# A change to a kernel

A Trainium2 kernel in Tile for eight cores. Each change is traced through the code before it is run; then its result is given, and at the end why.

## The inputs

From the reference program:

~~~python
kernel_name = 'mk_prb_d1_jaxref_r8_639fe7'
~~~

The reference program's inputs, by name, type and shape, before any split over the cores:

~~~text
L0_attn_x: bfloat16 [32, 256, 128]
L0_attn_W_el: bfloat16 [128, 24]
L0_attn_b_el: bfloat16 [24]
L0_attn_W_le: bfloat16 [24, 128]
L0_attn_b_le: bfloat16 [128]
L0_ffn_router_w: bfloat16 [8, 128]
L0_ffn_w1: bfloat16 [8, 512, 128]
L0_ffn_b1: bfloat16 [8, 512]
L0_ffn_w2: bfloat16 [8, 128, 512]
L0_ffn_b2: bfloat16 [8, 128]
~~~

## The kernel

This version passes the check below.

~~~python
import numpy as np
import ml_dtypes
import concourse.bass as bass
from concourse import mybir
from concourse.libnrt import (
    TRN2_NUM_CORES_PER_NODE,
    PhysicalAddress,
    get_dma_mask_from_physical,
    logical_to_physical_core_id,
)
F32 = mybir.dt.float32
BF16 = mybir.dt.bfloat16
ALU = mybir.AluOpType
ACTF = mybir.ActivationFunctionType
AX = mybir.AxisListType
ENG = mybir.EngineType
P = 128
NC = 8
E = 8
J = 8
CHUNKS = [(0, 4), (4, 2), (6, 2)]
LAG = 5
AHEAD = 4
U = 3
C = 128
NODE = TRN2_NUM_CORES_PER_NODE
_A = np.array([[1, 1, 1, 0, 1, 1, 1, 0, 0, 0, 1, 1], [1, 1, 0, 1, 1, 1, 0, 0, 0, 1, 1, 0], [1, 0, 1, 1, 1, 0, 0, 0, 1, 1, 0, 1], [0, 1, 1, 1, 0, 0, 0, 1, 1, 0, 1, 1], [0, 0, 0, 0, 1, 1, 1, 1, 1, 1, 1, 1], [1, 1, 1, 1, 0, 0, 0, 0, 0, 0, 0, 0], [0, 0, 0, 0, 1, 1, 1, 1, 0, 0, 0, 0], [1, 1, 0, 0, 1, 1, 0, 0, 1, 1, 0, 0], [1, 0, 1, 0, 1, 0, 1, 0, 1, 0, 1, 0], [0, 1, 0, 1, 0, 1, 0, 1, 0, 1, 0, 1], [1, 0, 0, 1, 1, 0, 0, 1, 1, 0, 0, 1], [0, 1, 1, 0, 0, 1, 1, 0, 0, 1, 1, 0]], dtype=np.float32)
def input_shard_spec():
    return {}
def _const_f32():
    out = np.zeros((128, 117), np.float64)
    ka = np.abs(np.fft.fftfreq(128)).astype(np.float32).astype(np.float64) + 1e-8
    out[:, 0] = -0.5 * ka
    out[:, 1] = -0.1 * ka * ka
    out[:, 2] = np.pi - ka
    out[:, 3] = np.pi / 2 + ka
    lx = np.log(np.array([2.0, 4.0, 8.0, 16.0, 32.0]))
    n = 5.0
    den = n * np.sum(lx * lx) - np.sum(lx) ** 2
    out[:, 4:9] = -(n * lx - np.sum(lx)) / den
    out[:, 9:17] = np.arange(8)
    for g in range(4):
        out[g:96:4, 17 + g] = 1.0
    for j in range(8):
        out[j:64:8, 21 + j] = 1.0
    flat = np.arange(8)[None, :] * 128 + np.arange(128)[:, None]
    for i, size in enumerate((4, 16, 64, 256, 1024)):
        out[:, 29 + 8 * i : 37 + 8 * i] = (flat < size) / size
        out[:, 69 + 8 * i : 77 + 8 * i] = flat < size
    out[:8, 109:117] = np.eye(8)
    return out.astype(np.float32)
def _const_cas():
    k = np.arange(128)
    ang = 2 * np.pi * np.outer(k, k) / 128
    cas = np.cos(ang) + np.sin(ang)
    return np.concatenate([cas, cas - cas[:, 0:1]], axis=1).astype(np.float32)
def _const_bf16():
    out = np.zeros((128, 3, 128), np.float32)
    out[:, 0, :] = np.eye(128)
    H = np.concatenate([_A.T, np.eye(12, dtype=np.float32)], axis=1)
    for g in range(4):
        for jj in range(12):
            for i in range(24):
                out[i * 4 + g, 1, jj * 4 + g] = H[jj, i]
            for i in range(12):
                out[jj * 4 + g, 2, i * 4 + g] = 1.0
    return out.astype(ml_dtypes.bfloat16)
def kernel(tc, ins, outs):
    nc = tc.nc
    ins = {k: v[tuple(slice(None) for _ in v.shape)] for k, v in ins.items()}
    x = ins["L0_attn_x"]
    w_el, b_el = ins["L0_attn_W_el"], ins["L0_attn_b_el"]
    w_le, b_le = ins["L0_attn_W_le"], ins["L0_attn_b_le"]
    rw, w1, b1 = ins["L0_ffn_router_w"], ins["L0_ffn_w1"], ins["L0_ffn_b1"]
    w2, b2 = ins["L0_ffn_w2"], ins["L0_ffn_b2"]
    out = outs[0][:, :, :]
    cf_d = nc.inline_tensor(_const_f32(), "ecc_cf")
    cs_d = nc.inline_tensor(_const_cas(), "ecc_cas")
    cb_d = nc.inline_tensor(_const_bf16(), "ecc_cb")
    v = nc.vector
    a = nc.scalar
    import contextlib
    with contextlib.ExitStack() as st:
        const = st.enter_context(tc.tile_pool(name="const", bufs=1))
        work = st.enter_context(tc.tile_pool(name="work", bufs=1))
        hpool = st.enter_context(tc.tile_pool(name="hpool", bufs=12))
        xpool = st.enter_context(tc.tile_pool(name="xpool", bufs=4))
        dram = st.enter_context(tc.tile_pool(name="dram", bufs=1, space=bass.MemoryType.DRAM))
        ph = st.enter_context(tc.tile_pool(name="ph", bufs=4, space=bass.MemoryType.PSUM))
        py = st.enter_context(tc.tile_pool(name="py", bufs=2, space=bass.MemoryType.PSUM))
        pm = st.enter_context(tc.tile_pool(name="pm", bufs=2, space=bass.MemoryType.PSUM))
        st.enter_context(tc.manual_schedule(engines={ENG.PE, ENG.DVE, ENG.Activation, ENG.Pool, ENG.SP}))
        def misc(shape, dt):
            return pm.tile(shape, dt, tag="m", name="m")
        xh = work.tile([8, C], BF16, name="xh")
        cf = const.tile([P, 117], F32, name="cf")
        cas = const.tile([P, 256], F32, name="cas")
        cb = const.tile([P, 3, P], BF16, name="cb")
        W1n = work.tile([P, E, 4, C], BF16, name="w1n")
        W2n = work.tile([P, E, 512], BF16, name="w2n")
        W1p = [work.tile([P, 4, C], BF16, name=f"w1p{e}") for e in range(E)]
        w1v = w1.rearrange("e (p k) c -> p e k c", k=4)
        w2v = w2.rearrange("e c f -> c e f")
        b1b = const.tile([P, E, 4], BF16, name="b1b")
        rwT = const.tile([P, E], BF16, name="rwT")
        wel = const.tile([P, 24], BF16, name="wel")
        bel = const.tile([1, 24], BF16, name="bel")
        ble = const.tile([1, C], BF16, name="ble")
        wle = const.tile([P, C], BF16, name="wle")
        b2r = const.tile([64, C], BF16, name="b2r")
        x_core = x.flatten_outer_dims().rearrange("(r t) c -> r t c", r=NC)
        xa = work.tile([P, 4, C], BF16, name="xa")
        xb = work.tile([P, 2, 2, C], BF16, name="xb")
        xs = [xa[:], xb[:, 0], xb[:, 1]]
        xtile = lambda j: xa[:, j, :] if j < 4 else xb[:, (j - 4) // 2, j % 2, :]
        with nc.allow_non_contiguous_dma(reason="small strided loads"):
            a.dma_start(out=cb[:], in_=cb_d[:, :, :])
            a.dma_start(out=W1n[:, 0], in_=w1v[:, 0])
            pid = nc.sync.partition_id()
            nc.sync.dma_start(
                out=xa[:], in_=x_core[bass.ds(pid, 1), 0:512, :].rearrange("r (p j) c -> (r p) j c", j=4)
            )
            nc.sync.dma_start(
                out=xb[:], in_=x_core[bass.ds(pid, 1), 512:1024, :].rearrange("r (h p j) c -> p (r h) j c", h=2, j=2)
            )
            a.dma_start(out=W2n[:, 0], in_=w2v[:, 0])
            a.dma_start(out=b1b[:], in_=b1.rearrange("e (p k) -> p e k", k=4))
            nc.sync.dma_start(out=rwT[:], in_=rw.rearrange("e c -> c e"))
            nc.sync.dma_start(out=cf[:], in_=cf_d[:, :])
            for e0, e1 in ((1, 2), (2, 4), (4, 6), (6, 8)):
                nc.sync.dma_start(out=W1n[:, e0:e1], in_=w1v[:, e0:e1])
                nc.sync.dma_start(out=W2n[:, e0:e1], in_=w2v[:, e0:e1])
            nc.sync.dma_start(out=cas[:], in_=cs_d[:, :])
            nc.gpsimd.dma_start(out=xh[:], in_=x[0, 0:8, :])
            nc.gpsimd.dma_start(out=wel[:], in_=w_el[:, :])
            nc.gpsimd.dma_start(out=bel[:], in_=b_el.unsqueeze(0))
            nc.gpsimd.dma_start(out=ble[:], in_=b_le.unsqueeze(0))
            nc.gpsimd.memset(wle[:], 0.0)
            nc.gpsimd.dma_start(out=wle[0:96, :], in_=w_le.unsqueeze(1).broadcast_to([24, 4, C]))
            nc.gpsimd.dma_start(out=b2r[:], in_=b2.unsqueeze(1).broadcast_to([E, 8, C]))
        ident = cb[:, 0, :]
        ones_f = const.tile([P, P], F32, name="ones_f")
        ones_b = const.tile([P, P], BF16, name="ones_b")
        epsT = const.tile([P, 1], F32, name="epsT")
        XN = work.tile([P, J, C], BF16, name="XN")
        v.memset(ones_b[:], 1.0)
        v.memset(epsT[:], 1e-5)
        v.memset(XN[:, :, 0:1], 1.0)
        v.memset(ones_f[:], 1.0)
        a.preload_act_table_set("natural_log_exp_and_others")
        warm = ph.tile([P, 512], F32, name="h", tag="h")
        for i in range(24):
            nc.tensor.matmul(warm[:, 0:128], lhsT=ones_b[:], rhs=ones_b[:], start=True, stop=True)
        load = {"s": 0.0, "v": 0.0}
        done = set()
        def pick(cs, cv, first=None):
            k = first if first and "G" not in done else "s" if load["s"] + cs <= load["v"] + cv else "v"
            load[k] += cs if k == "s" else cv
            return k
        def copy(dst, src, k):
            if k == "s":
                a.copy(dst, src)
            else:
                v.tensor_copy(dst, src)
        W1T, W2T = {}, {}
        def shift_w(e, eng):
            eng.tensor_tensor(out=W1p[e][:, :, 1:C], in0=W1n[:, e, :, 1:C],
                              in1=W1n[:, e, :, 0:1].broadcast_to([P, 4, C - 1]), op=ALU.subtract)
            eng.tensor_copy(W1p[e][:, :, 0:1], b1b[:, e, :].unsqueeze(2))
        def transposes(t, o, src):
            for k in range(4):
                nc.tensor.transpose(t[:, o + k, :], src(k), ident)
        def prep_w(e):
            t = misc([P, 8, P], BF16)
            transposes(t, 4, lambda k: W2n[:, e, :].rearrange("c (p k) -> c k p", k=4)[:, k, :])
            transposes(t, 0, lambda k: W1p[e][:, k, :])
            wt = work.tile([P, 8, P], BF16, name=f"wt{e}")
            copy(wt[:], t[:], pick(0.9, 0.6, "v"))
            W1T[e], W2T[e] = wt[:, 0:4, :], wt[:, 4:8, :]
        mv = work.tile([P, J, 2], F32, name="mv")
        rstd = work.tile([P, J], F32, name="rstd")
        xnTh = [work.tile([P, 512], BF16, name=f"xnT{h}") for h in range(2)]
        xTh = [work.tile([P, 512], BF16, name=f"xT{h}") for h in range(2)]
        xnT = [xnTh[0][:], xnTh[1][:, 0:256], xnTh[1][:, 256:512]]
        st6 = work.tile([P, J + 1, 6], F32, name="st6")
        mvh = work.tile([8, 2], F32, name="mvh")
        rh = work.tile([8, 1], F32, name="rh")
        s8 = work.tile([8, C], F32, name="s8")
        def raw_transpose(h):
            t = misc([P, 4, P], BF16)
            transposes(t, 0, lambda k: xtile(4 * h + k))
            return t
        def stats(js):
            for j in js:
                v.bn_stats(st6[:, j, :], xtile(j))
            for j in js:
                v.bn_aggr(mv[:, j, :], st6[:, j, :])
        def rs(dst, var, eps):
            a.activation(dst, var, ACTF.Ln, bias=eps, scale=1.0)
            a.activation(dst, dst, ACTF.Exp, scale=-0.5)
        def normalize(j):
            v.tensor_scalar(out=XN[:, j, 1:C], in0=xtile(j)[:, 1:C], scalar1=mv[:, j, 0:1],
                            scalar2=rstd[:, j : j + 1], op0=ALU.subtract, op1=ALU.mult)
        B = [P, J, E]
        rt = misc([P, 72], F32)
        flat = lambda t: t[:].rearrange("p j t -> p (j t)")
        tr = ph.tile([P, 4, P], BF16, name="h", tag="h")
        transposes(tr, 0, lambda k: xtile(k))
        a.copy(xTh[0][:], flat(tr))
        shift_w(0, v)
        stats(range(4))
        tw = ph.tile([P, 8, P], BF16, name="h", tag="h")
        wt0 = work.tile([P, 8, P], BF16, name="wt0")
        W1T[0], W2T[0] = wt0[:, 0:4, :], wt0[:, 4:8, :]
        transposes(tw, 4, lambda k: W2n[:, 0, :].rearrange("c (p k) -> c k p", k=4)[:, k, :])
        transposes(tw, 0, lambda k: W1p[0][:, k, :])
        rs(rstd[:, 0:4], mv[:, 0:4, 1], epsT[:])
        a.copy(wt0[:], tw[:])
        v.bn_stats(st6[0:8, J, :], xh[:])
        v.bn_stats(st6[:, 4, :], xtile(4))
        v.bn_aggr(mvh[:], st6[0:8, J, :])
        v.bn_aggr(mv[:, 4, :], st6[:, 4, :])
        tr1 = ph.tile([P, 4, P], BF16, name="h", tag="h")
        transposes(tr1, 0, lambda k: xtile(4 + k))
        for e in range(1, E):
            shift_w(e, nc.gpsimd)
        tn = misc([P, 4, P], BF16)
        warm = ph.tile([P, 512], F32, name="h", tag="h")
        nc.tensor.matmul(rt[:, 64:72], lhsT=ones_b[:], rhs=rwT[:], start=True, stop=True)
        for j in range(4):
            nc.tensor.matmul(rt[:, 8 * j : 8 * j + 8], lhsT=xTh[0][:, j * P : j * P + P], rhs=rwT[:], start=True, stop=True)
        for i in range(8):
            nc.tensor.matmul(warm[:, 0:128], lhsT=ones_b[:], rhs=ones_b[:], start=True, stop=True)
        for j in range(4):
            normalize(j)
            nc.tensor.transpose(tn[:, j, :], XN[:, j, :], ident)
        a.copy(xnTh[0][:], flat(tn))
        v.tensor_copy(xTh[1][:], flat(tr1))
        for j in range(4):
            nc.tensor.matmul(rt[:, 32 + 8 * j : 40 + 8 * j], lhsT=xTh[1][:, j * P : j * P + P], rhs=rwT[:], start=True, stop=True)
        stats((5, 6, 7))
        rs(rstd[:, 4:8], mv[:, 4:8, 1], epsT[:])
        rs(rh[:], mvh[:, 1:2], epsT[0:8, :])
        acc = work.tile([P, J, C], F32, name="acc")
        ob = [work.tile([P, n, C], BF16, name=f"ob{c}") for c, (_, n) in enumerate(CHUNKS)]
        G = work.tile(B, F32, name="G")
        GT = work.tile([64, P], BF16, name="GT")
        gd = dram.tile([E, J * P], BF16, name="gd")
        gBh = [work.tile([P, E - U, 512], BF16, name=f"gB{h}") for h in range(2)]
        gB = [gBh[0][:], gBh[1][:, :, 0:256], gBh[1][:, :, 256:512]]
        Cm = work.tile([P, P], BF16, name="Cm")
        CWg = work.tile([P, 4, P], BF16, name="CWg")
        welf = const.tile([P, 24], F32, name="welf")
        corr = work.tile([P, 256], BF16, name="corr")
        wlg = const.tile([P, 4, C], BF16, name="wlg")
        b2g = const.tile([64, J, C], BF16, name="b2g")
        nc.gpsimd.memset(CWg[:], 0.0)
        nc.gpsimd.tensor_copy(welf[:], wel[:])
        nc.gpsimd.tensor_tensor(out=wlg[:], in0=wle[:].unsqueeze(1).broadcast_to([P, 4, C]),
                                in1=cf[:, 17:21].unsqueeze(2).broadcast_to([P, 4, C]), op=ALU.mult)
        nc.gpsimd.tensor_tensor(out=b2g[:], in0=b2r[:].unsqueeze(1).broadcast_to([64, J, C]),
                                in1=cf[0:64, 21:29].unsqueeze(2).broadcast_to([64, J, C]), op=ALU.mult)
        def second_half():
            t = misc([P, 4, P], BF16)
            for j in range(4, 8):
                normalize(j)
                nc.tensor.transpose(t[:, j - 4, :], XN[:, j, :], ident)
                yield 0.23
            v.tensor_copy(xnTh[1][:], t[:].rearrange("p j t -> p (j t)"))
            done.add("xn1")
            yield 0.33
        def router():
            L = work.tile(B, F32, name="L")
            S = work.tile([P, J], F32, name="S")
            T1 = work.tile(B, F32, name="T1")
            OH = work.tile(B, F32, name="OH")
            EX = work.tile(B, F32, name="EX")
            Z = work.tile([P, J], F32, name="Z")
            M8 = work.tile(B, F32, name="M8")
            IX = work.tile(B, mybir.dt.uint16, name="IX")
            bj = lambda t: t.unsqueeze(1).broadcast_to(B)
            be = lambda t: t.unsqueeze(2).broadcast_to(B)
            v.tensor_tensor(out=T1[:], in0=bj(rt[:, 64:72]), in1=be(mv[:, :, 0]), op=ALU.mult)
            yield 0.26
            v.tensor_tensor(out=L[:], in0=rt[:, 0:64].rearrange("p (j e) -> p j e", e=E), in1=T1[:], op=ALU.subtract)
            yield 0.26
            for j in range(J):
                v.max(M8[:, j, :], L[:, j, :])
            yield 0.6
            v.tensor_tensor(out=T1[:], in0=L[:], in1=be(M8[:, :, 0]), op=ALU.subtract)
            for j in range(J):
                v.max_index(IX[:, j, :], M8[:, j, :], L[:, j, :])
                if j == 3:
                    v.tensor_tensor(out=T1[:], in0=T1[:], in1=be(rstd[:]), op=ALU.mult)
            a.activation(EX[:], T1[:], ACTF.Exp)
            yield 1.2
            v.tensor_tensor(out=OH[:], in0=bj(cf[:, 9:17]), in1=be(IX[:, :, 0]), op=ALU.is_equal)
            v.tensor_tensor(out=L[:], in0=bj(cf[:, 9:17]), in1=be(IX[:, :, 1]), op=ALU.is_equal)
            v.tensor_reduce(out=Z[:], in_=EX[:], axis=AX.X, op=ALU.add)
            v.tensor_tensor(out=OH[:], in0=OH[:], in1=L[:], op=ALU.add)
            yield 0.6
            v.tensor_tensor(out=EX[:], in0=EX[:], in1=OH[:], op=ALU.mult)
            yield 0.26
            v.tensor_reduce(out=S[:], in_=EX[:], axis=AX.X, op=ALU.add)
            yield 0.26
            v.scalar_tensor_tensor(out=S[:], in0=Z[:], scalar=1e-9, in1=S[:], op0=ALU.mult, op1=ALU.add)
            yield 0.2
            v.reciprocal(S[:], S[:])
            yield 0.25
            v.tensor_tensor(out=G[:], in0=EX[:], in1=be(S[:]), op=ALU.mult)
            gb = work.tile([P, E, J], BF16, name="gb")
            v.tensor_copy(gb[:], G[:].rearrange("p j e -> p e j"))
            done.add("G")
            yield 0.5
            yield 0.3
            t2 = misc([64, P], BF16)
            nc.tensor.transpose(t2[:], gb[:].rearrange("p e j -> p (e j)"), ident)
            v.tensor_copy(GT[:], t2[:])
            nc.sync.dma_start(out=gd[:].rearrange("e (j p) -> (e j) p", j=J), in_=GT[:])
            for e0, e1 in ((U, U + 1), (U + 1, E)):
                for h in range(2):
                    nc.sync.dma_start(out=gBh[h][:, e0 - U : e1 - U, :],
                                      in_=gd[e0:e1, h * 512 : h * 512 + 512].unsqueeze(0).broadcast_to([P, e1 - e0, 512]))
            yield 0.3
        def fractal():
            D5 = [P, 5, 8]
            b5 = lambda t: t.unsqueeze(1).broadcast_to(D5)
            sT = work.tile([P, 8], F32, name="sT")
            pr = work.tile(D5, F32, name="pr")
            mean = work.tile([P, 5], F32, name="mean")
            ly = work.tile([P, 5], F32, name="ly")
            D = work.tile([P, 1], F32, name="D")
            wd = work.tile([P, 1], F32, name="wd")
            ar = work.tile([P, 2], F32, name="ar")
            v.tensor_scalar(out=s8[:], in0=xh[:], scalar1=mvh[:, 0:1], scalar2=rh[:], op0=ALU.subtract, op1=ALU.mult)
            yield 0.5
            t = misc([P, 512], F32)
            nc.tensor.matmul(t[:, 0:8], lhsT=s8[:], rhs=cf[0:8, 109:117], start=True, stop=True)
            v.tensor_copy(sT[:], t[:, 0:8])
            yield 0.26
            v.tensor_tensor(out=pr[:], in0=b5(sT[:]), in1=cf[:, 29:69].rearrange("p (i r) -> p i r", r=8), op=ALU.mult)
            yield 0.5
            nc.tensor.matmul(t[:, 64:104], lhsT=ones_f[:], rhs=pr[:].rearrange("p i r -> p (i r)"), start=True, stop=True)
            yield 0.2
            v.tensor_reduce(out=mean[:], in_=t[:, 64:104].rearrange("p (i r) -> p i r", r=8), axis=AX.X, op=ALU.add)
            yield 0.26
            v.tensor_tensor(out=pr[:], in0=b5(sT[:]), in1=mean[:].unsqueeze(2).broadcast_to(D5), op=ALU.is_gt)
            yield 0.26
            v.tensor_tensor(out=pr[:], in0=pr[:], in1=cf[:, 69:109].rearrange("p (i r) -> p i r", r=8), op=ALU.mult)
            yield 0.5
            nc.tensor.matmul(t[:, 128:168], lhsT=ones_f[:], rhs=pr[:].rearrange("p i r -> p (i r)"), start=True, stop=True)
            yield 0.2
            v.tensor_reduce(out=ly[:], in_=t[:, 128:168].rearrange("p (i r) -> p i r", r=8), axis=AX.X, op=ALU.add)
            yield 0.2
            v.tensor_scalar_max(ly[:], ly[:], 1.0)
            yield 0.2
            a.activation(ly[:], ly[:], ACTF.Ln)
            yield 0.5
            v.tensor_tensor(out=ly[:], in0=ly[:], in1=cf[:, 4:9], op=ALU.mult)
            yield 0.2
            v.tensor_reduce(out=D[:], in_=ly[:], axis=AX.X, op=ALU.add)
            yield 0.2
            v.tensor_scalar(out=D[:], in0=D[:], scalar1=1.0, scalar2=2.0, op0=ALU.max, op1=ALU.min)
            yield 0.2
            v.tensor_scalar(out=wd[:], in0=D[:], scalar1=0.2, scalar2=1.0, op0=ALU.mult, op1=ALU.add)
            v.scalar_tensor_tensor(out=ar[:], in0=cf[:, 0:2], scalar=D[:], in1=cf[:, 2:4], op0=ALU.mult, op1=ALU.add)
            yield 0.26
            v.tensor_tensor(out=wd[:], in0=wd[:], in1=D[:], op=ALU.mult)
            yield 0.2
            v.tensor_scalar(out=ar[:], in0=ar[:], scalar1=wd[:], scalar2=None, op0=ALU.subtract)
            yield 0.2
            a.activation(ar[:], ar[:], ACTF.Sin)
            load["s"] += 1.3
            nc.tensor.matmul(t[:, 256:280], lhsT=cas[:, 0:128], rhs=welf[:], start=True, stop=True)
            yield 1.5
            f = work.tile([P, 1], F32, name="f")
            v.tensor_tensor(out=f[:], in0=ar[:, 0:1], in1=ar[:, 1:2], op=ALU.mult)
            yield 0.2
            vv = work.tile([P, 24], F32, name="vv")
            v.tensor_scalar(out=vv[:], in0=t[:, 256:280], scalar1=f[:], scalar2=1.0 / 128, op0=ALU.mult, op1=ALU.mult)
            cs = work.tile([P, P], F32, name="cs")
            v.tensor_scalar(out=cs[:], in0=cas[:, 0:128], scalar1=f[:], scalar2=1.0 / 128, op0=ALU.mult, op1=ALU.mult)
            yield 0.6
            t4 = misc([P, 160], F32)
            nc.tensor.matmul(t4[:, 128:152], lhsT=cas[:, 128:256], rhs=vv[:], start=True, stop=False)
            nc.tensor.matmul(t4[:, 128:152], lhsT=ident[0:1, :], rhs=bel[:], start=False, stop=True)
            nc.tensor.matmul(t4[:, 0:128], lhsT=cas[:, 128:256], rhs=cs[:], start=True, stop=False)
            nc.tensor.matmul(t4[:, 0:128], lhsT=ident[0:1, :], rhs=ble[:], start=False, stop=True)
            yield 0.4
            for g in range(4):
                v.tensor_copy(CWg[:, g, g:96:4], t4[:, 128:152])
            v.tensor_copy(Cm[:], t4[:, 0:128])
            yield 0.6
        def golay():
            t = misc([P, 512], F32)
            parts = [xnTh[g // 2][:, (g % 2) * 256 : (g % 2) * 256 + 256] for g in range(4)]
            for g in range(4):
                nc.tensor.matmul(t[:, 0:256], lhsT=CWg[:, g, :], rhs=parts[g], start=(g == 0), stop=(g == 3))
            yield 0.8
            bits = work.tile([P, 256], BF16, name="bits")
            v.tensor_scalar(out=bits[:], in0=t[:, 0:256], scalar1=0.0, scalar2=None, op0=ALU.is_gt)
            yield 0.6
            nc.tensor.matmul(t[:, 256:512], lhsT=cb[:, 1, :], rhs=bits[:], start=True, stop=True)
            yield 0.5
            syn = work.tile([P, 256], BF16, name="syn")
            v.tensor_scalar(out=syn[:], in0=t[:, 256:512], scalar1=0.5, scalar2=None, op0=ALU.is_gt)
            yield 0.6
            t3 = misc([P, 256], F32)
            nc.tensor.matmul(t3[:], lhsT=cb[:, 2, :], rhs=syn[:], start=True, stop=True)
            yield 0.5
            fix = work.tile([P, 256], BF16, name="fix")
            v.scalar_tensor_tensor(out=fix[:], in0=t3[:], scalar=3.5, in1=syn[:], op0=ALU.is_le, op1=ALU.mult)
            yield 0.4
            v.tensor_tensor(out=corr[:], in0=bits[:], in1=fix[:], op=ALU.not_equal)
            yield 0.3
        yacc, opened = {}, set()
        def acc_mm(c, q, lhsT, rhs, last=False):
            nc.tensor.matmul(yacc[c][:, q, :], lhsT=lhsT, rhs=rhs, start=c not in opened, stop=last, skip_group_check=True)
            opened.add(c)
        def base(c):
            j0, n = CHUNKS[c]
            for q in range(n):
                j = j0 + q
                acc_mm(c, q, xnT[c][:, q * P : q * P + P], Cm[:])
                acc_mm(c, q, corr[:, (j % 2) * P : (j % 2) * P + P], wlg[:, j // 2, :])
                acc_mm(c, q, GT[:], b2g[:, j, :])
        def gated(e, c):
            if e < U:
                return xnT[c]
            w = CHUNKS[c][1] * P
            xg = xpool.tile([P, 512], BF16, name="xg", tag="xg")
            v.tensor_tensor(out=xg[:, 0:w], in0=xnT[c], in1=gB[c][:, e - U, :], op=ALU.mult)
            load["v"] += 0.34 * w / 512
            return xg
        def ffn1(e, c, u, xin):
            w = CHUNKS[c][1] * P
            pk = 512 // w
            t = ph.tile([P, 512], F32, name="h", tag="h")
            for i in range(pk):
                nc.tensor.matmul(t[:, i * w : i * w + w], lhsT=W1T[e][:, u * pk + i, :], rhs=xin[:, 0:w], start=True, stop=True)
            hs = hpool.tile([P, 512], BF16, name="hs", tag="hs")
            if pick(0.48, 0.6, "s") == "s":
                a.activation(hs[:], t[:], ACTF.Relu)
            else:
                v.tensor_scalar_max(hs[:], t[:], 0.0)
            return hs
        def ffn2(e, c, q, hs, y, last):
            w = CHUNKS[c][1] * P
            pk = 512 // w
            for k in range(4):
                o = (k % pk) * w + q * P
                lhsT, rhs = hs[k // pk][:, o : o + P], W2T[e][:, k, :]
                if y is None:
                    acc_mm(c, q, lhsT, rhs, last and k == 3)
                else:
                    nc.tensor.matmul(y[:, q, :], lhsT=lhsT, rhs=rhs, start=(k == 0), stop=(k == 3))
        def gate(e, c, y):
            while "G" not in done:
                next(bg)
            j0, n = CHUNKS[c]
            for q in range(n):
                j = j0 + q
                in1 = xs[c][:, q, :] if e == 0 else acc[:, j, :]
                v.scalar_tensor_tensor(out=acc[:, j, :], in0=y[:, q, :], scalar=G[:, j, e : e + 1], in1=in1,
                                       op0=ALU.mult, op1=ALU.add)
                load["v"] += 0.26
        def finish_chunk(c):
            j0, n = CHUNKS[c]
            v.tensor_tensor(out=ob[c][:], in0=yacc[c][:], in1=acc[:, j0 : j0 + n, :], op=ALU.add)
        def background():
            yield from router()
            yield from second_half()
            yield from fractal()
            yield from golay()
        bg = background()
        credit = 0.0
        def pump(t):
            nonlocal credit
            credit += t
            while credit > 0:
                d = next(bg, None)
                if d is None:
                    credit = 0.0
                    return
                credit -= d
                load["v"] += 0.6 * d
        blocks = [(e, c) for c in (0, 1) for e in range(U)] + [(e, c) for e in range(U, E) for c in (0, 1)]
        blocks += [(e, 2) for e in range(E)]
        units = [(e, c, u) for e, c in blocks for u in range(CHUNKS[c][1])]
        start = {b: units.index((*b, 0)) for b in blocks}
        prep_at = {0: 1, 4: 2, 12: 3}
        for e in range(U, E - 1):
            prep_at[start[e, 0]] = e + 1
        xin, hs, y = {}, {}, {}
        for s in range(len(units) + LAG):
            if s + AHEAD < len(units):
                e, c, u = units[s + AHEAD]
                if u == 0 or s == 0:
                    xin[e, c] = gated(e, c)
            if s in prep_at:
                prep_w(prep_at[s])
            if s < len(units):
                e, c, u = units[s]
                while c and "xn1" not in done:
                    next(bg)
                if (e, c) not in xin:
                    xin[e, c] = gated(e, c)
                hs[e, c, u] = ffn1(e, c, u, xin[e, c])
            if s >= LAG:
                e, c, q = units[s - LAG]
                n = CHUNKS[c][1]
                if q == 0:
                    if e < U:
                        y[c] = py.tile([P, n, C], F32, name="y", tag="y")
                    elif e == U:
                        yacc[c] = py.tile([P, n, C], F32, name="y", tag="y")
                        y[c] = None
                        if c == 2:
                            base(2)
                    if c < 2 and e == E - 1:
                        base(c)
                ffn2(e, c, q, [hs[e, c, u] for u in range(n)], y[c], e == E - 1)
                if q == n - 1:
                    if y[c] is not None:
                        gate(e, c, y[c])
                    if e == E - 1:
                        finish_chunk(c)
            pump(0.5)
        out_core = out.flatten_outer_dims().rearrange("(r t) c -> r t c", r=NC)
        rx = [work.tile([P, NC - 1, n, C], BF16, name=f"rx{c}") for c, (_, n) in enumerate(CHUNKS)]
        with tc.collective(replica_groups=[list(range(NC))], shared_outs=[t[:] for t in rx], sems=len(CHUNKS)) as cc:
            for c, (j0, n) in enumerate(CHUNKS):
                dst = out_core[:, j0 * P : (j0 + n) * P, :].rearrange("r (p j) c -> p r j c", j=n)
                for arm in tc.SwitchCoreId([ENG.Pool, ENG.SP], n=4 * NODE):
                    lg = arm.logical
                    rank = lg % NC
                    chip0 = lg - rank
                    phys = [logical_to_physical_core_id(chip0 % NODE + r, arm.node_id_4 & 1, trn_type="TRN2") for r in range(NC)]
                    if rank != 0:
                        pa = PhysicalAddress.from_phys(phys[0])
                        mask = get_dma_mask_from_physical(phys[rank], phys[0])
                        cc.remote_dma(rx[c][:, rank - 1, :, :], ob[c][:], remote_sem=cc.sems[c],
                                      pid=pa.pnc, routing_id=pa.rid, dma_engine_mask=mask)
                    else:
                        if c == 0:
                            cc.wait_entry_barrier(synchronizes=[])
                        m = sum(bin(get_dma_mask_from_physical(phys[r], phys[0])).count("1") for r in range(1, NC))
                        nc.sync.dma_start(out=dst[:, 0], in_=ob[c][:])
                        cc.wait_inc(cc.sems[c], m, acquire=[rx[c][:]])
                        nc.sync.dma_start(out=dst[:, 1:NC], in_=rx[c][:])
~~~

## The check

Each version is built for the chip and then run in the instruction-level simulator with its race detector on. The run must end, and the outputs must be finite and agree with the reference within bounds. A version can fail by a data race, a semaphore race, a deadlock, NaN or inf, wrong values, a read of memory that it has not written, or a refusal by the build. The simulator fills memory that was never written with NaN and refuses most reads of bytes that still belong to an earlier tile. Tile gives a tile its slot at its first write; tiles of one tag take their slots in the order in which the code first writes them, while other ready work may be reordered; a deadlock over slots is found when the kernel is built.

## Change 1, to the kernel above

~~~diff
--- before.py
+++ after.py
@@ -151,11 +151,14 @@
         warm = ph.tile([P, 512], F32, name="h", tag="h")
         for i in range(24):
             nc.tensor.matmul(warm[:, 0:128], lhsT=ones_b[:], rhs=ones_b[:], start=True, stop=True)
-        load = {"s": 0.0, "v": 0.0}
+        load = {"s": 0.0, "v": 1.0}
         done = set()
         def pick(cs, cv, first=None):
             k = first if first and "G" not in done else "s" if load["s"] + cs <= load["v"] + cv else "v"
-            load[k] += cs if k == "s" else cv
+            if k == "s":
+                load["s"] += cs
+            else:
+                busy(cv)
             return k
         def copy(dst, src, k):
             if k == "s":
@@ -264,64 +267,75 @@
             t = misc([P, 4, P], BF16)
             for j in range(4, 8):
                 normalize(j)
-                nc.tensor.transpose(t[:, j - 4, :], XN[:, j, :], ident)
-                yield 0.23
+                yield 0.23, 0
+            yield 0, 2
+            transposes(t, 0, lambda k: XN[:, 4 + k, :])
+            yield 0, 1
             v.tensor_copy(xnTh[1][:], t[:].rearrange("p j t -> p (j t)"))
             done.add("xn1")
-            yield 0.33
+            yield 0.33, 0
         def router():
             L = work.tile(B, F32, name="L")
             S = work.tile([P, J], F32, name="S")
             T1 = work.tile(B, F32, name="T1")
             OH = work.tile(B, F32, name="OH")
             EX = work.tile(B, F32, name="EX")
+            EX2 = work.tile(B, F32, name="EX2")
             Z = work.tile([P, J], F32, name="Z")
             M8 = work.tile(B, F32, name="M8")
             IX = work.tile(B, mybir.dt.uint16, name="IX")
             bj = lambda t: t.unsqueeze(1).broadcast_to(B)
             be = lambda t: t.unsqueeze(2).broadcast_to(B)
             v.tensor_tensor(out=T1[:], in0=bj(rt[:, 64:72]), in1=be(mv[:, :, 0]), op=ALU.mult)
-            yield 0.26
+            yield 0.14, 0
             v.tensor_tensor(out=L[:], in0=rt[:, 0:64].rearrange("p (j e) -> p j e", e=E), in1=T1[:], op=ALU.subtract)
-            yield 0.26
+            yield 0.14, 0
             for j in range(J):
                 v.max(M8[:, j, :], L[:, j, :])
-            yield 0.6
+                if j % 2:
+                    yield 0.15, 0
             v.tensor_tensor(out=T1[:], in0=L[:], in1=be(M8[:, :, 0]), op=ALU.subtract)
+            yield 0.14, 0
             for j in range(J):
                 v.max_index(IX[:, j, :], M8[:, j, :], L[:, j, :])
-                if j == 3:
+                if j == 1:
                     v.tensor_tensor(out=T1[:], in0=T1[:], in1=be(rstd[:]), op=ALU.mult)
+                if j % 2:
+                    yield 0.2, 0
             a.activation(EX[:], T1[:], ACTF.Exp)
-            yield 1.2
             v.tensor_tensor(out=OH[:], in0=bj(cf[:, 9:17]), in1=be(IX[:, :, 0]), op=ALU.is_equal)
+            yield 0.14, 0
             v.tensor_tensor(out=L[:], in0=bj(cf[:, 9:17]), in1=be(IX[:, :, 1]), op=ALU.is_equal)
+            yield 0.14, 0
+            v.tensor_tensor(out=OH[:], in0=OH[:], in1=L[:], op=ALU.add)
+            yield 0.14, 1
+            v.tensor_tensor(out=EX2[:], in0=EX[:], in1=OH[:], op=ALU.mult)
+            yield 0.14, 0
             v.tensor_reduce(out=Z[:], in_=EX[:], axis=AX.X, op=ALU.add)
-            v.tensor_tensor(out=OH[:], in0=OH[:], in1=L[:], op=ALU.add)
-            yield 0.6
-            v.tensor_tensor(out=EX[:], in0=EX[:], in1=OH[:], op=ALU.mult)
-            yield 0.26
-            v.tensor_reduce(out=S[:], in_=EX[:], axis=AX.X, op=ALU.add)
-            yield 0.26
+            yield 0.14, 0
+            v.tensor_reduce(out=S[:], in_=EX2[:], axis=AX.X, op=ALU.add)
+            yield 0.14, 0
             v.scalar_tensor_tensor(out=S[:], in0=Z[:], scalar=1e-9, in1=S[:], op0=ALU.mult, op1=ALU.add)
-            yield 0.2
+            yield 0.1, 0
             v.reciprocal(S[:], S[:])
-            yield 0.25
-            v.tensor_tensor(out=G[:], in0=EX[:], in1=be(S[:]), op=ALU.mult)
+            yield 0.12, 0
             gb = work.tile([P, E, J], BF16, name="gb")
-            v.tensor_copy(gb[:], G[:].rearrange("p j e -> p e j"))
+            v.tensor_tensor(out=gb[:].rearrange("p e j -> p j e"), in0=EX2[:], in1=be(S[:]), op=ALU.mult)
+            yield 0.14, 0
+            v.tensor_tensor(out=G[:], in0=EX2[:], in1=be(S[:]), op=ALU.mult)
             done.add("G")
-            yield 0.5
-            yield 0.3
+            yield 0.14, 1
             t2 = misc([64, P], BF16)
             nc.tensor.transpose(t2[:], gb[:].rearrange("p e j -> p (e j)"), ident)
+            yield 0, 1
             v.tensor_copy(GT[:], t2[:])
             nc.sync.dma_start(out=gd[:].rearrange("e (j p) -> (e j) p", j=J), in_=GT[:])
             for e0, e1 in ((U, U + 1), (U + 1, E)):
                 for h in range(2):
                     nc.sync.dma_start(out=gBh[h][:, e0 - U : e1 - U, :],
                                       in_=gd[e0:e1, h * 512 : h * 512 + 512].unsqueeze(0).broadcast_to([P, e1 - e0, 512]))
-            yield 0.3
+            done.add("gB")
+            yield 0.13, 0
         def fractal():
             D5 = [P, 5, 8]
             b5 = lambda t: t.unsqueeze(1).broadcast_to(D5)
@@ -332,87 +346,117 @@
             D = work.tile([P, 1], F32, name="D")
             wd = work.tile([P, 1], F32, name="wd")
             ar = work.tile([P, 2], F32, name="ar")
+            yield 0, 10
             v.tensor_scalar(out=s8[:], in0=xh[:], scalar1=mvh[:, 0:1], scalar2=rh[:], op0=ALU.subtract, op1=ALU.mult)
-            yield 0.5
+            yield 0.26, 2
             t = misc([P, 512], F32)
             nc.tensor.matmul(t[:, 0:8], lhsT=s8[:], rhs=cf[0:8, 109:117], start=True, stop=True)
+            yield 0, 1
             v.tensor_copy(sT[:], t[:, 0:8])
-            yield 0.26
+            yield 0.07, 0
             v.tensor_tensor(out=pr[:], in0=b5(sT[:]), in1=cf[:, 29:69].rearrange("p (i r) -> p i r", r=8), op=ALU.mult)
-            yield 0.5
+            yield 0.11, 2
             nc.tensor.matmul(t[:, 64:104], lhsT=ones_f[:], rhs=pr[:].rearrange("p i r -> p (i r)"), start=True, stop=True)
-            yield 0.2
+            yield 0, 1
             v.tensor_reduce(out=mean[:], in_=t[:, 64:104].rearrange("p (i r) -> p i r", r=8), axis=AX.X, op=ALU.add)
-            yield 0.26
+            yield 0.11, 0
             v.tensor_tensor(out=pr[:], in0=b5(sT[:]), in1=mean[:].unsqueeze(2).broadcast_to(D5), op=ALU.is_gt)
-            yield 0.26
+            yield 0.11, 0
             v.tensor_tensor(out=pr[:], in0=pr[:], in1=cf[:, 69:109].rearrange("p (i r) -> p i r", r=8), op=ALU.mult)
-            yield 0.5
+            yield 0.11, 2
             nc.tensor.matmul(t[:, 128:168], lhsT=ones_f[:], rhs=pr[:].rearrange("p i r -> p (i r)"), start=True, stop=True)
-            yield 0.2
+            yield 0, 1
             v.tensor_reduce(out=ly[:], in_=t[:, 128:168].rearrange("p (i r) -> p i r", r=8), axis=AX.X, op=ALU.add)
-            yield 0.2
+            yield 0.11, 0
             v.tensor_scalar_max(ly[:], ly[:], 1.0)
-            yield 0.2
+            yield 0.07, 2
             a.activation(ly[:], ly[:], ACTF.Ln)
-            yield 0.5
+            yield 0, 2
             v.tensor_tensor(out=ly[:], in0=ly[:], in1=cf[:, 4:9], op=ALU.mult)
-            yield 0.2
+            yield 0.07, 0
             v.tensor_reduce(out=D[:], in_=ly[:], axis=AX.X, op=ALU.add)
-            yield 0.2
+            yield 0.07, 0
             v.tensor_scalar(out=D[:], in0=D[:], scalar1=1.0, scalar2=2.0, op0=ALU.max, op1=ALU.min)
-            yield 0.2
+            yield 0.07, 0
             v.tensor_scalar(out=wd[:], in0=D[:], scalar1=0.2, scalar2=1.0, op0=ALU.mult, op1=ALU.add)
             v.scalar_tensor_tensor(out=ar[:], in0=cf[:, 0:2], scalar=D[:], in1=cf[:, 2:4], op0=ALU.mult, op1=ALU.add)
-            yield 0.26
+            yield 0.2, 0
             v.tensor_tensor(out=wd[:], in0=wd[:], in1=D[:], op=ALU.mult)
-            yield 0.2
+            yield 0.07, 0
             v.tensor_scalar(out=ar[:], in0=ar[:], scalar1=wd[:], scalar2=None, op0=ALU.subtract)
-            yield 0.2
+            yield 0.13, 2
             a.activation(ar[:], ar[:], ACTF.Sin)
-            load["s"] += 1.3
+            load["s"] += 1.5
             nc.tensor.matmul(t[:, 256:280], lhsT=cas[:, 0:128], rhs=welf[:], start=True, stop=True)
-            yield 1.5
+            yield 0, 4
             f = work.tile([P, 1], F32, name="f")
             v.tensor_tensor(out=f[:], in0=ar[:, 0:1], in1=ar[:, 1:2], op=ALU.mult)
-            yield 0.2
+            yield 0.07, 0
             vv = work.tile([P, 24], F32, name="vv")
             v.tensor_scalar(out=vv[:], in0=t[:, 256:280], scalar1=f[:], scalar2=1.0 / 128, op0=ALU.mult, op1=ALU.mult)
+            yield 0.15, 0
             cs = work.tile([P, P], F32, name="cs")
             v.tensor_scalar(out=cs[:], in0=cas[:, 0:128], scalar1=f[:], scalar2=1.0 / 128, op0=ALU.mult, op1=ALU.mult)
-            yield 0.6
+            yield 0.26, 2
             t4 = misc([P, 160], F32)
             nc.tensor.matmul(t4[:, 128:152], lhsT=cas[:, 128:256], rhs=vv[:], start=True, stop=False)
             nc.tensor.matmul(t4[:, 128:152], lhsT=ident[0:1, :], rhs=bel[:], start=False, stop=True)
             nc.tensor.matmul(t4[:, 0:128], lhsT=cas[:, 128:256], rhs=cs[:], start=True, stop=False)
             nc.tensor.matmul(t4[:, 0:128], lhsT=ident[0:1, :], rhs=ble[:], start=False, stop=True)
-            yield 0.4
+            yield 0, 2
             for g in range(4):
                 v.tensor_copy(CWg[:, g, g:96:4], t4[:, 128:152])
+            yield 0.35, 0
             v.tensor_copy(Cm[:], t4[:, 0:128])
-            yield 0.6
-        def golay():
+            yield 0.2, 2
             t = misc([P, 512], F32)
             parts = [xnTh[g // 2][:, (g % 2) * 256 : (g % 2) * 256 + 256] for g in range(4)]
             for g in range(4):
                 nc.tensor.matmul(t[:, 0:256], lhsT=CWg[:, g, :], rhs=parts[g], start=(g == 0), stop=(g == 3))
-            yield 0.8
+            yield 0, 2
             bits = work.tile([P, 256], BF16, name="bits")
             v.tensor_scalar(out=bits[:], in0=t[:, 0:256], scalar1=0.0, scalar2=None, op0=ALU.is_gt)
-            yield 0.6
+            yield 0.33, 2
             nc.tensor.matmul(t[:, 256:512], lhsT=cb[:, 1, :], rhs=bits[:], start=True, stop=True)
-            yield 0.5
+            yield 0, 2
             syn = work.tile([P, 256], BF16, name="syn")
             v.tensor_scalar(out=syn[:], in0=t[:, 256:512], scalar1=0.5, scalar2=None, op0=ALU.is_gt)
-            yield 0.6
+            yield 0.33, 2
             t3 = misc([P, 256], F32)
             nc.tensor.matmul(t3[:], lhsT=cb[:, 2, :], rhs=syn[:], start=True, stop=True)
-            yield 0.5
+            yield 0, 2
             fix = work.tile([P, 256], BF16, name="fix")
             v.scalar_tensor_tensor(out=fix[:], in0=t3[:], scalar=3.5, in1=syn[:], op0=ALU.is_le, op1=ALU.mult)
-            yield 0.4
+            yield 0.4, 0
             v.tensor_tensor(out=corr[:], in0=bits[:], in1=fix[:], op=ALU.not_equal)
-            yield 0.3
+            done.add("corr")
+            yield 0.2, 0
+        STEP = 0.53
+        clock = {"v": 0.5, "step": 0}
+        streams = {"router": [router(), 0], "xn1": [second_half(), 0], "fractal": [fractal(), 0]}
+        def busy(t):
+            clock["v"] = max(clock["v"], clock["step"] * STEP) + t
+            load["v"] += t
+        def advance(name):
+            d = next(streams[name][0], None)
+            if d is None:
+                del streams[name]
+            else:
+                busy(d[0])
+                streams[name][1] = clock["step"] + d[1]
+        def pump():
+            clock["v"] = max(clock["v"], clock["step"] * STEP)
+            while True:
+                ran = False
+                for name in list(streams):
+                    if streams[name][1] <= clock["step"] and clock["v"] < (clock["step"] + 1) * STEP:
+                        advance(name)
+                        ran = True
+                if not ran:
+                    break
+        def need(what, name):
+            while what not in done:
+                advance(name)
         yacc, opened = {}, set()
         def acc_mm(c, q, lhsT, rhs, last=False):
             nc.tensor.matmul(yacc[c][:, q, :], lhsT=lhsT, rhs=rhs, start=c not in opened, stop=last, skip_group_check=True)
@@ -427,10 +471,11 @@
         def gated(e, c):
             if e < U:
                 return xnT[c]
+            need("gB", "router")
             w = CHUNKS[c][1] * P
             xg = xpool.tile([P, 512], BF16, name="xg", tag="xg")
             v.tensor_tensor(out=xg[:, 0:w], in0=xnT[c], in1=gB[c][:, e - U, :], op=ALU.mult)
-            load["v"] += 0.34 * w / 512
+            busy(0.34 * w / 512)
             return xg
         def ffn1(e, c, u, xin):
             w = CHUNKS[c][1] * P
@@ -455,35 +500,17 @@
                 else:
                     nc.tensor.matmul(y[:, q, :], lhsT=lhsT, rhs=rhs, start=(k == 0), stop=(k == 3))
         def gate(e, c, y):
-            while "G" not in done:
-                next(bg)
+            need("G", "router")
             j0, n = CHUNKS[c]
             for q in range(n):
                 j = j0 + q
                 in1 = xs[c][:, q, :] if e == 0 else acc[:, j, :]
                 v.scalar_tensor_tensor(out=acc[:, j, :], in0=y[:, q, :], scalar=G[:, j, e : e + 1], in1=in1,
                                        op0=ALU.mult, op1=ALU.add)
-                load["v"] += 0.26
+                busy(0.26)
         def finish_chunk(c):
             j0, n = CHUNKS[c]
             v.tensor_tensor(out=ob[c][:], in0=yacc[c][:], in1=acc[:, j0 : j0 + n, :], op=ALU.add)
-        def background():
-            yield from router()
-            yield from second_half()
-            yield from fractal()
-            yield from golay()
-        bg = background()
-        credit = 0.0
-        def pump(t):
-            nonlocal credit
-            credit += t
-            while credit > 0:
-                d = next(bg, None)
-                if d is None:
-                    credit = 0.0
-                    return
-                credit -= d
-                load["v"] += 0.6 * d
         blocks = [(e, c) for c in (0, 1) for e in range(U)] + [(e, c) for e in range(U, E) for c in (0, 1)]
         blocks += [(e, 2) for e in range(E)]
         units = [(e, c, u) for e, c in blocks for u in range(CHUNKS[c][1])]
@@ -493,6 +520,7 @@
             prep_at[start[e, 0]] = e + 1
         xin, hs, y = {}, {}, {}
         for s in range(len(units) + LAG):
+            clock["step"] = s
             if s + AHEAD < len(units):
                 e, c, u = units[s + AHEAD]
                 if u == 0 or s == 0:
@@ -501,8 +529,8 @@
                 prep_w(prep_at[s])
             if s < len(units):
                 e, c, u = units[s]
-                while c and "xn1" not in done:
-                    next(bg)
+                if c:
+                    need("xn1", "xn1")
                 if (e, c) not in xin:
                     xin[e, c] = gated(e, c)
                 hs[e, c, u] = ffn1(e, c, u, xin[e, c])
@@ -518,6 +546,7 @@
                         if c == 2:
                             base(2)
                     if c < 2 and e == E - 1:
+                        need("corr", "fractal")
                         base(c)
                 ffn2(e, c, q, [hs[e, c, u] for u in range(n)], y[c], e == E - 1)
                 if q == n - 1:
@@ -525,7 +554,7 @@
                         gate(e, c, y[c])
                     if e == E - 1:
                         finish_chunk(c)
-            pump(0.5)
+            pump()
         out_core = out.flatten_outer_dims().rearrange("(r t) c -> r t c", r=NC)
         rx = [work.tile([P, NC - 1, n, C], BF16, name=f"rx{c}") for c, (_, n) in enumerate(CHUNKS)]
         with tc.collective(replica_groups=[list(range(NC))], shared_outs=[t[:] for t in rx], sems=len(CHUNKS)) as cc:
~~~

### Trace

1. Hunks in the diff's order.
- `load["v"]` starts at 1.0; `pick` calls `busy(cv)` for the Vector branch.
- `second_half`: four `normalize` calls, then four transposes together, then the copy to `xnTh[1]`; PSUM tag "m".
- `router`: new tile `EX2` [128,8,8] fp32; the `rstd` multiply moves to j == 1; `gb` is written directly by a `tensor_tensor`, before `G`; the transpose to `t2` (tag "m") and the copy to `GT` become separate stages; "gB" is marked done.
- `fractal`: new yield pairs, a first delay of 10, and `golay` appended; tag "m" tiles `t`, `t4`, `t`, `t3`.
- `busy`, `advance`, `pump`, `need` replace `background`: three generators now interleave.
- `gated` needs "gB", `gate` needs "G", c > 0 needs "xn1", `base` needs "corr" for c < 2.

2. Names. Does `pick` call `busy` before it exists? `pick` is called only from `prep_w` and `ffn1`, both first run in the final loop. `busy`, `clock` and `streams` are bound in `kernel` before that loop, and closures resolve at call time. The removed `pump(t)` has one caller, now `pump()`. The question closes.

3. Loop bounds. Units: blocks (0..2, chunk 0) give units 0-11, (0..2, chunk 1) give 12-17, then (3,0) starts at 18, (3,1) at 22, (4,0) at 24, (5,0) at 30, (6,0) at 36, (7,0) at 42; chunk 2 takes 48-63. `prep_at` is {0:1, 4:2, 12:3, 18:4, 24:5, 30:6, 36:7}. Can `pump` spin? Every yield has either a positive time, which raises `clock["v"]`, or a delay of at least 1 step. It ends.

4. First trips. s=0: `prep_w(1)` takes "v" because "G" is not done; clock 0.5+0.6 = 1.1, above 0.53, so nothing runs. s=1: 1.1 against 1.06, nothing. s=2, limit 1.59: router `T1` (1.24), `normalize(4)` (1.47), fractal's empty first stage (due 12), router `L` (1.61). `rt` has its last read here. s=3: two `max` pairs and `normalize(5)`, 2.14. s=4: `prep_w(2)` brings 2.74, over 2.65. s=5: two `max` pairs and `normalize(6)`. s=6: the `T1` subtract, `normalize(7)`, indices 0-1 with the `rstd` multiply. s=7: more indices; xn1 is put off to step 9.

5. s=8: unit 3 closes block (0,0), so `gate` runs `need("G", "router")`. The remainder of the router up to `G` is emitted at once, ahead of the `scalar_tensor_tensor` that reads `G[:, j, e : e + 1]`. The clock reaches about 5.78, then 6.82 after four gates. `gb` and `G` are both written by this point.

6. Router data. Is `EX` lost before `Z`? The product goes to `EX2`; `EX` keeps the full exponentials, and `v.tensor_reduce(out=Z[:], in_=EX[:]` still reads them. `S` sums `EX2`. `L` is overwritten by `is_equal` only after all eight `max_index` calls have read it. The `T1` multiply at j == 1 follows the subtract and precedes `Exp`. `gb` was bf16 of fp32 `G`; now the same product is rounded on output by a Vector op into SBUF, with a three-dimensional view of all 64 elements. The values agree, and the operands are one engine's, in SBUF. Cross-engine edges come from the tile tracking.

7. Tag "m" has two slots, and this is where interleaving could lock. A bad case: `second_half`'s transposes or fractal's `t` hold both slots with their releasing copy not yet emitted, while a `prep_w` transposes on the in-order PE. Its releasing copy would then sit behind the blocked one. The tiles are therefore listed by first write.

8. `rt`, `tn` first; `tn` is released by `a.copy(xnTh[0]...)` before the loop. `prep_w(1)` at s=0 uses that slot beside `rt`, and its copy is emitted at once. `rt` ends at s=2; `prep_w(2)` at s=4 opens and closes alone. `second_half` calls `misc` at s=2 but first writes later; the slot is given at that first write, so the early call holds nothing.

9. Does `second_half` transpose at step 9 by `pump`? The clock is 6.82 after s=8, and `clock["v"] < (clock["step"] + 1) * STEP` does not hold at s=9-11 (at most 6.36). At s=9-11 `pump` runs nothing. At s=12 `prep_w(3)` comes first: transposes and copy together (loads s 5.76+0.9 = 6.66 against v 7.32+0.6, so Scalar). Then unit 12 has c=1 and `need("xn1", "xn1")` emits transposes and copy back to back. No foreign tile falls between them. `xnT[1]` is thus written before `ffn1(0,1,0)` reads it.

10. Next, s=14: unit 18 is (3,0), and `gated` runs `need("gB", "router")`: `t2` transpose, `GT` copy and the DMAs together, all before the multiply that reads `gB[0][:, 0, :]`. The store to `gd` waits on the earlier `GT` copy and the loads of `gBh` on that store, so the Vector engine does not wait on its own later work. `t2` closes here.

11. Fractal. The clock is about 10.39 at s=19, under 10.6: the spent router and xn1 generators are deleted and `s8` is emitted, due again at 21. At s=21 (about 11.51 against 11.66) the first matmul opens `t`. From here only fractal and `prep_w` use tag "m". `t` holds one slot until `vv` reads `t[:, 256:280]`; each `prep_w` at 24, 30, 36 takes the other and emits its copy immediately, on Scalar or Vector. `t4` first writes after that `vv` read is emitted; the Golay `t` first writes after the `Cm` copy; `t3` after `syn` was read out of `t`. So at most two live tiles, each release emitted before the next claim. A small error in the clock only moves fractal's stages against `prep_w`, which keeps this count.

12. Two fp32 groups share the bank of `t4`, as do columns of `t`. Does a start flag clear an unfinished sum? In `t4` the group on 128:152 ends before that on 0:128 starts, all in one stage. In `t` every later start comes after the earlier group is complete; the Trainium skill's PSUM page says a first matmul clears written bits over the bank but not data. The Golay sum of four `CWg` matmuls is emitted in one stage. Values survive.

13. Consumers. `base(0)` runs at s=47 (unit 42) for e=7 after `need("corr", "fractal")`, which drains what is left of `CWg`, `Cm` and `corr` in order; `base(1)` follows. `base(2)` comes at unit 54, later still. "corr" is marked before the generator ends, so `advance` never meets a deleted name while still needed. `GT` dates from s=14.

14. Other pools. Tag "h" (4 slots): the Relu for each tile is emitted with it. Tag "y": block (0,0) is gated at s=8 before later y tiles; yacc order is unchanged. `xpool`: multiplies at 14, 18, 20, 24, 26; the fifth reuses (3,0), last read by `ffn1` at s=21. `hpool`: the first Relu output of a four-unit block is last read eight steps on, within 12. The collective is untouched.

15. Weighing: no fault found on the printed lines. The riskiest new access is `second_half`'s split claim of a tag "m" slot, closed by `need("xn1", "xn1")` at s=12 with the clock holding `pump` back before it, and by fractal's first write of a tag "m" tile only at s=21. The forecast is a pass, with some doubt left in the builder's slot placement.

Verdict before the run: it passes the check (chance of passing: 90 in 100).

### Result

The version passed the check.

## Why change 1 passed

A near version read memory that it had not written, or went out of bounds:

~~~text
concourse.bass_interp.WorkerFailure: Worker process crashed during simulation: 1 (exit code 1), 2 (exit code 1), 3 (exit code 1), 4 (exit code 1), 5 (exit code 1), 6 (exit code 1), 7 (exit code 1), 8 (exit code 1)
Worker 1 raised RuntimeError: Attempt to read data for sbuf tensor gB0_311 (id: 50) accessed memory that's uninitialized
(The other workers' errors are in this exception's `raised`, and on stderr.)
~~~

From that version to this one:

~~~diff
--- before.py
+++ after.py
@@ -335,4 +335,5 @@
                     nc.sync.dma_start(out=gBh[h][:, e0 - U : e1 - U, :],
                                       in_=gd[e0:e1, h * 512 : h * 512 + 512].unsqueeze(0).broadcast_to([P, e1 - e0, 512]))
+            done.add("gB")
             yield 0.13, 0
         def fractal():
@@ -471,4 +472,5 @@
             if e < U:
                 return xnT[c]
+            need("gB", "router")
             w = CHUNKS[c][1] * P
             xg = xpool.tile([P, 512], BF16, name="xg", tag="xg")
~~~

The place most easily broken is `gated(e, c)` for e >= `U`. Its multiply reads `gB[c][:, e - U, :]`, which only the router's last stage fills, by `nc.sync.dma_start(out=gBh[h]...` from `gd`. After the change the router runs in small stages paced by `clock`, and `need("G", "router")` drains it only as far as `done.add("G")`. Without a further guard, the stages for `t2`, `GT` and the DMAs are left to `pump`, which emits nothing while `clock["v"]` is ahead.

By the trace's count, the first such read is emitted at s=14 for unit 18, and `pump` had not reached those stages. The pair `done.add("gB")` and `need("gB", "router")` makes the order of emission certain: `gated` advances the router past the DMA calls before it emits the multiply. The tile tracking then supplies the wait on the DMA.

The near version lacks exactly those two lines, and its run stopped on a read of `gB0_311` as uninitialized. That is the `gBh[0]` tile, and the only line that reads it is the `gated` multiply for chunk 0. The deciding rule comes from the code and the message: a read emitted before its writer has no earlier write to wait for.

On a chip. No chip run of this version is shown, and a pass in the simulator leaves that open.

The trace in hindsight. The forecast was right. Step 10 decided it: `need("gB", "router")` emits the transpose, copy and DMAs before the multiply that reads `gB[0][:, 0, :]`. The near version's message confirms that this guard was needed. Step 15 named another access as riskiest: "The riskiest new access is `second_half`'s split claim of a tag "m" slot"; the near version shows the `gB` read was the one that failed. Step 14 says "multiplies at 14, 18, 20, 24, 26"; with `AHEAD` 4 and units 18, 22, 24, 28, 30 the multiplies at those steps hold, so its reuse check stands. The result settles the doubt over slot placement in the build. The clock values in steps 4, 9 and 11 are hand sums that no run printed.

To carry over. When producers are moved into generators paced by an estimated clock, check that the last write of each consumer's own producer is emitted before it, not merely an earlier milestone of the same generator.
